# A change to a kernel

A Trainium2 kernel in Tile for eight cores. Each change is traced through the code before it is run; then its result is given, and at the end why.

## The inputs

From the reference program:

~~~python
kernel_name = 'mk_conv_preact_d2_conv_nhwc768_r4_8c146f'
_drawn_inputs = setup_float32
def setup_float32(seed: int=0):
    np.random.seed(seed)
    _w = jnp.asarray
    def _rec_inputs():
        import jax
        import jax.numpy as jnp
        _gk = jax.random.key(0)
        x = -0.0001538 + 1 * jax.random.normal(jax.random.fold_in(_gk, 1), (8, 32, 32, 192), jnp.float32)
        return x
    x = _rec_inputs()
    def _L0_conv_setup():
        import jax, jax.numpy as jnp
        import numpy as np
        DIM = 192
        NUM_HEADS = 12
        key = jax.random.key(0)
        k1, k2, k3 = jax.random.split(key, 3)
        x = jax.random.normal(k1, (8, 32, 32, DIM), dtype=jnp.float32)
        lim_qkv = float(np.sqrt(6.0 / (DIM + 3 * DIM)))
        lim_o = float(np.sqrt(6.0 / (DIM + DIM)))
        w_qkv = jax.random.uniform(k2, (DIM, 3 * DIM), jnp.float32, -lim_qkv, lim_qkv)
        w_o = jax.random.uniform(k3, (DIM, DIM), jnp.float32, -lim_o, lim_o)
        return {'x': x, 'w_qkv': w_qkv, 'w_o': w_o}
    _L0_conv_all = _L0_conv_setup()
    _L0_conv_in = {k: v for k, v in _L0_conv_all.items() if k in ('w_qkv', 'w_o')}
    del _L0_conv_all
    def _L1_conv_setup():
        import jax, jax.numpy as jnp
        import numpy as np
        DIM = 192
        NUM_BLOCKS = 4
        BLOCK = DIM // NUM_BLOCKS
        SCALE = 0.02
        def _block_mul(t, w):
            return jnp.einsum('...bd,bdk->...bk', t, w)
        key = jax.random.key(0)
        ks = jax.random.split(key, 7)
        x = jax.random.normal(ks[0], (8, 16, 16, DIM), dtype=jnp.float32)
        w1 = SCALE * jax.random.normal(ks[1], (2, NUM_BLOCKS, BLOCK, BLOCK), dtype=jnp.float32)
        b1 = SCALE * jax.random.normal(ks[2], (2, NUM_BLOCKS, BLOCK), dtype=jnp.float32)
        w2 = SCALE * jax.random.normal(ks[3], (2, NUM_BLOCKS, BLOCK, BLOCK), dtype=jnp.float32)
        b2 = SCALE * jax.random.normal(ks[4], (2, NUM_BLOCKS, BLOCK), dtype=jnp.float32)
        lim = 1.0 / np.sqrt(DIM)
        bias_w = jax.random.uniform(ks[5], (DIM, DIM), minval=-lim, maxval=lim, dtype=jnp.float32)
        bias_b = jax.random.uniform(ks[6], (DIM,), minval=-lim, maxval=lim, dtype=jnp.float32)
        return {'x': x, 'w1': w1, 'b1': b1, 'w2': w2, 'b2': b2, 'bias_w': bias_w, 'bias_b': bias_b}
    _L1_conv_all = _L1_conv_setup()
    _L1_conv_in = {k: v for k, v in _L1_conv_all.items() if k in ('w1', 'b1', 'w2', 'b2', 'bias_w', 'bias_b')}
    del _L1_conv_all
    return {'x': x, 'L0_conv_w_qkv': _L0_conv_in['w_qkv'], 'L0_conv_w_o': _L0_conv_in['w_o'], 'L1_conv_w1': _L1_conv_in['w1'], 'L1_conv_b1': _L1_conv_in['b1'], 'L1_conv_w2': _L1_conv_in['w2'], 'L1_conv_b2': _L1_conv_in['b2'], 'L1_conv_bias_w': _L1_conv_in['bias_w'], 'L1_conv_bias_b': _L1_conv_in['bias_b']}
def setup_float32(seed=0):
    import zlib
    import numpy as np
    out = dict(_drawn_inputs(seed))
    spreads = {}
    factors = {'L1_conv_w1': 3.392, 'L1_conv_b1': 8.0, 'L1_conv_w2': 2.739}
    for name, (base, spread) in spreads.items():
        noise = np.random.default_rng([zlib.crc32(name.encode()), seed]).standard_normal(out[name].shape)
        drawn = base * np.exp(spread * noise) if base else spread * noise
        out[name] = jnp.asarray(drawn.astype(out[name].dtype))
    for name, factor in factors.items():
        out[name] = (out[name] * factor).astype(out[name].dtype)
    return out
def setup_inputs():
    return {k: jnp.asarray(v).astype(jnp.bfloat16) for k, v in setup_float32(0).items()}
~~~

## The kernel

This version passes the check below.

~~~python
from collections import deque
import contextlib
import ml_dtypes
import numpy as np
import concourse.bass as bass
import concourse.tile as tile
from concourse import mybir
from concourse.libnrt import PhysicalAddress, get_dma_mask_from_physical, logical_to_physical_core_id
BF = mybir.dt.bfloat16
F32 = mybir.dt.float32
U32 = mybir.dt.uint32
ACT = mybir.ActivationFunctionType
ALU = mybir.AluOpType
RG = [list(range(8))]
PIECES = [(0, 0, 0, 64), (0, 0, 64, 128), (0, 1, 0, 128), (1, 0, 0, 128), (1, 1, 0, 64), (1, 1, 64, 128)]
SAFE = 240.0
def input_shard_spec():
    return {"x": (("core_a", "core_b", "hbm"), None, None, None)}
def _consts():
    p = np.arange(128)[:, None]
    a = np.arange(4)[None, :]
    tok = p * 4 + a
    h, w = tok // 32, tok % 32
    ke = np.arange(272)
    kh = np.concatenate([2 * (ke // 17), 2 * (ke // 17) + 1])
    kw = np.concatenate([ke % 17, ke % 17])
    th = 2 * np.pi * ((h[:, :, None] * kh + w[:, :, None] * kw) % 32) / 32.0
    fwd = np.concatenate([np.cos(th), -np.sin(th)], axis=2) / 32.0
    c = np.where((kw == 0) | (kw == 16), 1.0, 2.0) / 32.0
    thi = th.transpose(2, 1, 0).reshape(544, 512)
    ire = c[:, None] * np.cos(thi)
    iim = -c[:, None] * np.sin(thi)
    inv = np.zeros((128, 10, 512))
    for par in range(2):
        o = 272 * par
        for j in range(2):
            inv[:, 4 * par + j] = ire[o + j * 128:o + (j + 1) * 128]
            inv[:, 4 * par + 2 + j] = iim[o + j * 128:o + (j + 1) * 128]
        inv[64 * par:64 * par + 16, 8 + par] = ire[o + 256:o + 272]
        inv[64 * par + 32:64 * par + 48, 8 + par] = iim[o + 256:o + 272]
    bf = ml_dtypes.bfloat16
    g = np.kron(np.eye(16), np.ones((6, 6)) / 6144.0).astype(np.float32)
    blk = np.zeros((128, 6), np.float32)
    blk[:, 0:4] = np.kron(np.eye(4), np.ones((32, 1)))
    blk[0, 4] = blk[32, 4] = blk[64, 5] = blk[96, 5] = 1 / 6144.0
    return fwd.astype(bf), inv.astype(bf), g, blk
def kernel(tc, ins, outs):
    nc = tc.nc
    x = ins["x"]
    out = outs[0]
    fwd_np, inv_np, g_np, blk_np = _consts()
    fwd_d = nc.inline_tensor(fwd_np, name="c_fwd")
    inv_d = nc.inline_tensor(inv_np, name="c_inv")
    g_d = nc.inline_tensor(g_np, name="c_g")
    blk_d = nc.inline_tensor(blk_np, name="c_blk")
    V, S, P, T = nc.vector, nc.scalar, nc.gpsimd, nc.tensor
    W, NCH = 256, 4
    with contextlib.ExitStack() as es:
        es.enter_context(tc.manual_schedule(engines={mybir.EngineType.PE, mybir.EngineType.SP}))
        cst = es.enter_context(tc.sbuf_pool(name="cst", bufs=1))
        ppool = es.enter_context(tc.sbuf_pool(name="pp", bufs=12))
        wk = es.enter_context(tc.sbuf_pool(name="wk", bufs=2))
        dq = es.enter_context(tc.tile_pool(name="dq", bufs=1, space=bass.MemoryType.DRAM))
        xs = cst.tile([128, 2, 2, 2, 192], BF, name="xs")
        xv = x[:, :, :, :].flatten().rearrange("(s p a c) -> p s a c", s=2, p=128, a=4)
        for h, eng in ((0, nc.sync), (1, nc.scalar)):
            eng.dma_start(out=xs[:, h].rearrange("p s a c -> p s (a c)"), in_=xv[:, :, 2 * h:2 * h + 2].rearrange("p s a c -> p s (a c)"))
        def of_u(t, u):
            return t[:, u // 4, u % 2, (u // 2) % 2, :]
        warm = cst.tile([128, 512], BF, name="warm")
        V.memset(warm[:].bitcast(U32), 0)
        ident = cst.tile([128, 128], BF, name="ident")
        P.memset(ident[:], 1.0)
        P.affine_select(ident[:], ident[:], pattern=[[-1, 128]], compare_op=ALU.is_equal, fill=0.0, base=0, channel_multiplier=1)
        wqkv = cst.tile([96, 2, 576], BF, name="wqkv")
        nc.scalar.dma_start(out=wqkv[:], in_=ins["L0_conv_w_qkv"][:, :].rearrange("(a p) n -> p a n", p=96))
        blk = cst.tile([128, 6], F32, name="blk")
        nc.sync.dma_start(out=blk[:], in_=blk_d[:, :])
        gm = cst.tile([96, 96], F32, name="gm")
        nc.sync.dma_start(out=gm[:], in_=g_d[:, :])
        wo = cst.tile([96, 2, 192], BF, name="wo")
        nc.sync.dma_start(out=wo[:], in_=ins["L0_conv_w_o"][:, :].rearrange("(a p) n -> p a n", p=96))
        bw = cst.tile([96, 2, 192], BF, name="bw")
        nc.sync.dma_start(out=bw[:], in_=ins["L1_conv_bias_w"][:, :].rearrange("(a p) n -> p a n", p=96))
        w1bd = cst.tile([96, 2, 3, 96], BF, name="w1bd")
        w2bd = cst.tile([96, 2, 2, 96], BF, name="w2bd")
        wqp = cst.tile([96, 2, 12, 32], BF, name="wqp")
        wkp = cst.tile([96, 2, 12, 32], BF, name="wkp")
        V.memset(wkp[:].bitcast(U32), 0)
        V.memset(wqp[:].bitcast(U32), 0)
        ones = cst.tile([128, 32], BF, name="ones")
        V.memset(ones[:], 1.0)
        P.memset(w1bd[:].bitcast(U32), 0)
        P.memset(w2bd[:].bitcast(U32), 0)
        for hf in range(2):
            for b in range(2):
                sl = slice(48 * b, 48 * b + 48)
                nc.sync.dma_start(out=w1bd[sl, hf, 0:2, sl], in_=ins["L1_conv_w1"][:, 2 * hf + b, :, :].rearrange("r d k -> d r k"))
                nc.sync.dma_start(out=w2bd[sl, hf, :, sl], in_=ins["L1_conv_w2"][:, 2 * hf + b, :, :].rearrange("r d k -> d r k"))
        b1 = cst.tile([96, 2, 2], BF, name="b1")
        b2c = cst.tile([96, 2, 2], BF, name="b2c")
        for hf in range(2):
            nc.sync.dma_start(out=b1[:, :, hf:hf + 1], in_=ins["L1_conv_b1"][:, 2 * hf:2 * hf + 2, :].rearrange("r b k -> (b k) r").unsqueeze(2))
            nc.sync.dma_start(out=b2c[:, :, hf:hf + 1], in_=ins["L1_conv_b2"][:, 2 * hf:2 * hf + 2, :].rearrange("r b k -> (b k) r").unsqueeze(2))
        brow = cst.tile([97, 2, 2, 96], BF, name="brow")
        nc.sync.dma_start(out=brow[96:97, :, :, :], in_=ins["L1_conv_b2"][:, :, :].rearrange("r (h b) k -> h r (b k)", h=2).unsqueeze(0))
        bbrow = cst.tile([97, 192], BF, name="bbrow")
        nc.sync.dma_start(out=bbrow[96:97, :], in_=ins["L1_conv_bias_b"][:].unsqueeze(0))
        fwd = cst.tile([128, 4, 1088], BF, name="fwd")
        inv = cst.tile([128, 10, 512], BF, name="inv")
        for t in range(0, 4, 2):
            nc.sync.dma_start(out=fwd[:, t:t + 2, :], in_=fwd_d[:, t:t + 2, :])
        nc.sync.dma_start(out=inv[:], in_=inv_d[:, :, :])
        pid = nc.sync.partition_id()
        for hf in range(2):
            P.tensor_copy(wkp[:, hf, :, 0:16], wqkv[:, hf, 192:384].rearrange("p (h d) -> p h d", h=12))
        for hf in range(2):
            P.tensor_copy(wqp[:, hf, :, 0:16], wqkv[:, hf, 0:192].rearrange("p (h d) -> p h d", h=12))
        vaug = cst.tile([128, 8, 12, 17], BF, name="vaug")
        V.memset(vaug[:, :, :, 16:17], 1.0)
        mhalf = cst.tile([96, 2], F32, name="mhalf")
        P.memset(mhalf[:], -0.5)
        xT = cst.tile([96, 2, 1024], BF, name="xT")
        xn = cst.tile([96, 2, 1024], BF, name="xn")
        qT = cst.tile([128, 3, 1024], BF, name="qT")
        kT = cst.tile([128, 3, 1024], BF, name="kT")
        ats = [cst.tile([128, 2, 192], BF, name=f"at{c}") for c in range(NCH)]
        x1 = cst.tile([128, 8, 192], BF, name="x1")
        x1T = cst.tile([97, 2, 1024], BF, name="x1T")
        r1 = cst.tile([97, 2, 560], BF, name="r1")
        i1 = cst.tile([96, 2, 560], BF, name="i1")
        sums = cst.tile([96, 2, 2, NCH], F32, name="sums")
        def rstd_from(mean, ex2, name):
            var = wk.tile([96, 2], F32, name=f"var{name}", bufs=1)
            for hf in range(2):
                V.scalar_tensor_tensor(var[:, hf:hf + 1], mean[:, hf:hf + 1], mean[:, hf:hf + 1], ex2[:, hf:hf + 1], ALU.mult, ALU.subtract, reverse1=True)
            anchor["var"] = V.tensor_scalar(var[:], var[:], 0.0, 1e-5, ALU.max, ALU.add)
            rs = wk.tile([96, 2], F32, name=f"rs{name}", bufs=1)
            anchor["pow"] = P.tensor_tensor(rs[:], var[:], mhalf[:], ALU.pow)
            return rs
        anchor = {}
        def later(ins, name):
            tc.add_manual_dep(ins.ins, anchor[name].ins.name, mybir.DependencyInfo(mybir.DependencyClass.NoSync, mybir.DependencyReason.SCHED_ONLY))
        def qk_proj(dst, wp, g, c0, c1, ps, eng):
            n = c1 - c0
            for hf in range(2):
                T.matmul(ps[:, 0:n], wp[:, hf, 4 * g:4 * g + 4, :].rearrange("p h d -> p (h d)"), xn[:, hf, c0:c1], start=hf == 0, stop=hf == 1)
            if eng == 0:
                V.tensor_copy(dst[:, g, c0:c1], ps[:, 0:n])
            else:
                S.copy(dst[:, g, c0:c1], ps[:, 0:n])
        with tc.psum_pool(name="ps0", bufs=1) as ps0:
            tcols = (0, 256, 512, 1024)
            xTp = [ps0.tile([96, 2, tcols[i + 1] - tcols[i]], BF, name=f"xTp{i}") for i in range(3)]
            xsq = wk.tile([128, 2, 2, 2, 192], BF, name="xsq", bufs=1)
            for h in range(2):
                V.tensor_tensor(xsq[:, h], xs[:, h], xs[:, h], ALU.mult)
            sp = ps0.tile([128, 192], F32, name="sp")
            def col_sums(k, h):
                for a in range(2):
                    for s in range(2):
                        q = 2 * k + s
                        T.matmul(sp[32 * q:32 * q + 32, :], ones[:], (xs, xsq)[k][:, h, s, a, :], start=(h, a) == (0, 0), stop=(h, a) == (1, 1), tile_position=(0, 32 * q), skip_group_check=True)
            def tr(u):
                i = min(u // 2, 2)
                o = u * 128 - tcols[i]
                for hf in range(2):
                    T.transpose(xTp[i][:, hf, o:o + 128], of_u(xs, u)[:, hf * 96:(hf + 1) * 96], ident[:])
            col_sums(0, 0)
            tr(0)
            col_sums(0, 1)
            col_sums(1, 0)
            col_sums(1, 1)
            red = wk.tile([128, 32], F32, name="red", bufs=1)
            V.tensor_reduce(red[:], sp[:].rearrange("p (g c) -> p g c", c=6), mybir.AxisListType.X, ALU.add)
            redx = wk.tile([128, 32, 6], F32, name="redx", bufs=1)
            V.tensor_copy(redx[:], red[:].unsqueeze(2).broadcast_to([128, 32, 6]))
            tr(1)
            S.copy(xT[:, :, 0:256], xTp[0][:])
            tr(2)
            tr(3)
            S.copy(xT[:, :, 256:512], xTp[1][:])
            gp = ps0.tile([96, 2, 2], F32, name="gp")
            for hf in range(2):
                T.matmul(gp[:, hf, :], redx[:, 16 * hf:16 * hf + 16, :].rearrange("p g c -> p (g c)"), blk[:, 4:6], start=True, stop=True)
            for u in range(4, 8):
                tr(u)
            for hf in range(2):
                S.copy(xT[:, hf, 512:1024], xTp[2][:, hf, :])
            gs1 = wk.tile([96, 2, 2], F32, name="gs1", bufs=1)
            V.tensor_copy(gs1[:], gp[:])
            rs1 = rstd_from(gs1[:, :, 0], gs1[:, :, 1], "1")
            def normalize(c0, c1):
                return [V.tensor_scalar(xn[:, hf, c0:c1], xT[:, hf, c0:c1], gs1[:, hf, 0:1], rs1[:, hf:hf + 1], ALU.subtract, ALU.mult) for hf in range(2)]
            normalize(0, 256)
            wm = ps0.tile([128, 512], F32, name="wm")
            for _ in range(3):
                T.matmul(wm[:], warm[:, 0:128], warm[:], start=True, stop=True)
            kq = [ps0.tile([128, 256], F32, name=f"kq{i}") for i in range(2)]
            for hf in range(2):
                for i, w in enumerate((wkp, wqp)):
                    T.matmul(kq[i][:], w[:, hf, 0:4, :].rearrange("p h d -> p (h d)"), xn[:, hf, 0:256], start=hf == 0, stop=hf == 1)
            anchor["k"] = V.tensor_copy(kT[:, 0, 0:256], kq[0][:])
            S.copy(qT[:, 0, 0:256], kq[1][:])
            for c0, c1 in ((256, 512), (512, 1024)):
                for ins in normalize(c0, c1):
                    later(ins, "k")
        rcv, ys = {}, []
        setup = [P.memset(x1T[96:97, :, :].bitcast(U32), 0x3F803F80), P.memset(r1[0:96, :, 544:560], 0.0),
                 P.memset(r1[96:97, :, :].bitcast(U32), 0x3F803F80), P.memset(i1[:, :, 544:560], 0.0)]
        for h in range(2):
            ys.append(cst.tile([128, 2, 2, 192], BF, name=f"y{h}"))
            for s in range(2):
                rcv[h, s] = cst.tile([128, 7, 2, 192], BF, name=f"rcv{h}{s}")
                setup.append(P.memset(rcv[h, s][:].bitcast(U32), 0))
        for ins in setup:
            later(ins, "pow")
        part = cst.tile([96, 2, 4, 272], F32, name="part")
        pbf = cst.tile([96, 2, 4, 272], BF, name="pbf")
        xf = cst.tile([96, 2, 4, 272], BF, name="xf")
        w2cr = cst.tile([97, 2, 192], BF, name="w2cr")
        w2ci = cst.tile([96, 2, 192], BF, name="w2ci")
        bwT = cst.tile([96, 2, 192], BF, name="bwT")
        b1f = cst.tile([96, 2, 2], F32, name="b1f")
        psA = es.enter_context(tc.psum_pool(name="psA", bufs=1, reuse_waits="tile"))
        psM = es.enter_context(tc.psum_pool(name="psM", bufs=1, reuse_waits="tile"))
        def mbank(k):
            pool, tag = ((psM, "m"), (psA, "av"))[k]
            return pool.tile([128, 512], F32, name="mb", tag=tag)
        def v_proj(tp, k):
            ps = mbank(k)[:, 0:384].rearrange("p (t n) -> p t n", t=2)
            for i in range(2):
                t = 2 * tp + i
                for hf in range(2):
                    T.matmul(ps[:, i, :], xn[:, hf, t * 128:(t + 1) * 128], wqkv[:, hf, 384:576], start=hf == 0, stop=hf == 1)
            V.tensor_copy(vaug[:, 2 * tp:2 * tp + 2, :, 0:16], ps.rearrange("p t (h d) -> p t h d", h=12))
        def setup_w2(hf):
            def run():
                tp = psM.tile([96, 2, 96], BF, name="w2t", tag="m")
                for r in range(2):
                    T.transpose(tp[:, r, :], w2bd[:, hf, r, :], ident[0:96, 0:96])
                w2t = wk.tile([96, 2, 96], BF, name="w2ts", bufs=2)
                V.tensor_copy(w2t[:], tp[:])
                setup_state[hf] = w2t
            def run2():
                w2t = setup_state[hf]
                pp = psM.tile([97, 3, 96], F32, name="w2p", tag="m")
                T.matmul(pp[0:96, 0, :], w2t[:, 0, :], w2bd[:, hf, 1, :], start=True, stop=True)
                T.matmul(pp[0:96, 1, :], w2t[:, 1, :], w2bd[:, hf, 1, :], start=True, stop=True)
                T.matmul(pp[96:97, 2, :], b2c[:, 0, hf:hf + 1], w2bd[:, hf, 1, :], start=True, stop=True)
                later(V.tensor_copy(w2cr[0:96, hf, 0:96], w2bd[:, hf, 0, :]), "mm")
                V.tensor_copy(w2cr[0:96, hf, 96:192], pp[0:96, 0, :])
                later(V.tensor_scalar(w2ci[:, hf, 0:96], w2bd[:, hf, 1, :], -1.0, None, ALU.mult), "mm")
                V.tensor_tensor(w2ci[:, hf, 96:192], w2bd[:, hf, 0, :], pp[0:96, 1, :], ALU.subtract)
                later(V.tensor_copy(w2cr[96:97, hf, 0:96], brow[96:97, hf, 0, :]), "mm")
                V.tensor_tensor(w2cr[96:97, hf, 96:192], pp[96:97, 2, :], brow[96:97, hf, 1, :], ALU.add)
            return [run, run2]
        setup_state = {}
        def setup_misc():
            later(V.tensor_scalar(w1bd[:, :, 2, :], w1bd[:, :, 1, :], -1.0, None, ALU.mult), "mm")
            later(V.tensor_copy(b1f[:], b1[:]), "mm")
            bp = psM.tile([96, 2, 192], BF, name="bwt", tag="m")
            for ci in range(2):
                for oi in range(2):
                    T.transpose(bp[:, ci, oi * 96:(oi + 1) * 96], bw[:, oi, ci * 96:(ci + 1) * 96], ident[0:96, 0:96])
            V.tensor_copy(bwT[:], bp[:])
        order = [(c, g) for c in range(NCH) for g in range(3)]
        qkmax = cst.tile([128, 2, 3, 4], F32, name="qkmax")
        guard = {}
        def guard_abs(i, t, g, h, after):
            ins = V.tensor_reduce(qkmax[:, i, g, h:h + 1], t[:, g, h * 256:(h + 1) * 256], mybir.AxisListType.X, ALU.max, apply_absolute_value=True)
            tc.add_manual_dep(ins.ins, after.ins.name, mybir.DependencyInfo(mybir.DependencyClass.NoSync, mybir.DependencyReason.SCHED_ONLY))
        def guard_flag():
            qk = wk.tile([128, 2, 3], F32, name="qk", bufs=1)
            V.tensor_reduce(qk[:], qkmax[:], mybir.AxisListType.X, ALU.max)
            bnd = wk.tile([128, 3], F32, name="bnd", bufs=1)
            V.tensor_tensor(bnd[:], qk[:, 0, :], qk[:, 1, :], ALU.mult)
            bp = mbank(0)
            for g in range(3):
                T.matmul(bp[0:1, 4 * g:4 * g + 4], bnd[:, g:g + 1], blk[:, 0:4], start=True, stop=True)
            top = wk.tile([1, 1], F32, name="top", bufs=1)
            V.tensor_reduce(top[:], bp[0:1, 0:12], mybir.AxisListType.X, ALU.max)
            flag = wk.tile([1, 1], U32, name="flag", bufs=1)
            V.tensor_scalar(flag[:], top[:], SAFE, None, ALU.is_le)
            guard["safe"] = nc.values_load(flag[0:1, 0:1], min_val=0, max_val=1, skip_runtime_bounds_check_because="a comparison gives 0 or 1")
        banks = [(c, g, kp, j) for c, g in order for kp in range(4) for j in range(4)]
        tiles = [banks[i:i + 3] for i in range(0, len(banks), 3)]
        NT = len(tiles)
        ptiles = {}
        avp = {}
        fills = deque()
        def fill(cost, fn):
            fills.append((cost, fn))
        def post_norm(c, g, av):
            rc = wk.tile([128, 2, 4, 1], F32, name="rc")
            V.reciprocal(rc[:], av[:, :, :, 16:17])
            o = ats[c][:, :, 64 * g:64 * g + 64].rearrange("p q (j d) -> p q j d", j=4)
            V.tensor_tensor(o, av[:, :, :, 0:16], rc[:].broadcast_to([128, 2, 4, 16]), ALU.mult)
        def post_tr(c, at):
            atp = psM.tile([96, 2, W], BF, name="atp", tag="m")
            for hf in range(2):
                for q in range(2):
                    T.transpose(atp[:, hf, q * 128:(q + 1) * 128], at[:, q, hf * 96:(hf + 1) * 96], ident[:])
            aT = wk.tile([96, 2, W], BF, name="aT")
            V.tensor_copy(aT[:], atp[:])
            return aT
        def post_x1(c, aT, q, k=0):
            xp = mbank(k)[:, 0:192]
            for hf in range(2):
                T.matmul(xp, aT[:, hf, q * 128:(q + 1) * 128], wo[:, hf, :], start=hf == 0, stop=hf == 1)
            V.tensor_tensor(x1[:, 2 * c + q, :], xp, of_u(xs, 2 * c + q), ALU.add)
        def post_xeo(c):
            xeo = wk.tile([128, 2, 192], BF, name="xeo")
            V.tensor_tensor(xeo[:, 0, :], x1[:, 2 * c, :], x1[:, 2 * c + 1, :], ALU.add)
            anchor["xeo"] = V.tensor_tensor(xeo[:, 1, :], x1[:, 2 * c, :], x1[:, 2 * c + 1, :], ALU.subtract)
            return xeo
        def post_x1T(c, aT, oh, k=0):
            xtp = mbank(k)[0:96, 0:W]
            for hf in range(2):
                T.matmul(xtp, wo[:, hf, oh * 96:(oh + 1) * 96], aT[:, hf, :], start=hf == 0, stop=hf == 1)
            cs = slice(c * W, (c + 1) * W)
            V.scalar_tensor_tensor(x1T[0:96, oh, cs], xtp, 0.0, xT[:, oh, cs], ALU.add, ALU.add, accum_out=sums[:, oh, 0, c:c + 1])
            sq = wk.tile([96, W], BF, name="sqs")
            V.scalar_tensor_tensor(sq[:], x1T[0:96, oh, cs], 0.0, x1T[0:96, oh, cs], ALU.add, ALU.mult, accum_out=sums[:, oh, 1, c:c + 1])
        def post_dft(cs, xeos, hf, f):
            dp = psM.tile([96, 272], F32, name="dp", tag="m")
            for n, (c, xeo) in enumerate(zip(cs, xeos)):
                T.matmul(dp[:], xeo[:, f % 2, hf * 96:(hf + 1) * 96], fwd[:, c, f * 272:(f + 1) * 272], start=n == 0, stop=n == len(cs) - 1)
            if cs[0] == 0:
                V.tensor_copy(part[:, hf, f, :], dp[:])
            else:
                V.tensor_tensor(pbf[:, hf, f, :], dp[:], part[:, hf, f, :], ALU.add)
        xeos = {}
        def queue_post(c, at):
            st = xeos[c] = {}
            fill(430, lambda: st.update(aT=post_tr(c, at)))
            fill(320, lambda: post_x1(c, st["aT"], 0))
            fill(320, lambda: (post_x1(c, st["aT"], 1), st.update(xeo=post_xeo(c))))
            fill(430, lambda: post_x1T(c, st["aT"], 0))
            fill(430, lambda: post_x1T(c, st["aT"], 1))
            if c == 0:
                return
            cs = (0, 1) if c == 1 else (c,)
            for hf in range(2):
                for f in range(4):
                    fill(230 * len(cs), lambda hf=hf, f=f: post_dft(cs, [xeos[k]["xeo"] for k in cs], hf, f))
        ps_scores = contextlib.ExitStack()
        psS = ps_scores.enter_context(tc.psum_pool(name="psS", bufs=2, reuse_waits="tile"))
        if True:
            def emit_scores(i):
                ps = psS.tile([128, 3, 512], F32, name="sps", tag="s")
                for k in range(2):
                    for b, (c, g, kp, j) in enumerate(tiles[i]):
                        r = slice(32 * j, 32 * j + 16)
                        kt = 2 * kp + k
                        T.matmul(ps[:, b, k * W:(k + 1) * W], kT[r, g, kt * 128:(kt + 1) * 128], qT[r, g, c * W:(c + 1) * W], start=True, stop=True, tile_position=(32 * j, 0))
                pt = ppool.tile([128, 3, 2, W], BF, name="pt", tag="pt")
                S.activation(pt[:].rearrange("p a k w -> p (a k w)"), ps[:].rearrange("p a w -> p (a w)"), ACT.Exp, scale=0.25)
                ptiles[i] = pt
            def emit_av(unit):
                i, b, (c, g, kp, j) = unit
                if (kp, j) == (0, 0):
                    avp[c, g] = mbank(1)[:, 0:136].rearrange("p (q h d) -> p q h d", q=2, h=4)
                for k in range(2):
                    for q in range(2):
                        anchor["mm"] = T.matmul(avp[c, g][:, q, j, :], ptiles[i][:, b, k, q * 128:(q + 1) * 128], vaug[:, 2 * kp + k, 4 * g + j, :],
                                 start=(kp, j, k, q) == (0, 0, 0, 0), stop=(kp, j, k, q) == (3, 3, 1, 1), skip_group_check=True)
                if (kp, j) == (3, 3) and (c, g) != order[-1]:
                    post_norm(c, g, avp[c, g])
                    if g == 2 and c < NCH - 1:
                        queue_post(c, ats[c])
                    return False
                return True
            def safe_attention():
                q_d = dq.tile([12, 8, 16, 128], BF, name="q_d")
                k_d = dq.tile([12, 16, 1024], BF, name="k_d")
                v_d = dq.tile([12, 8, 128, 17], BF, name="v_d")
                a_d = dq.tile([12, 8, 128, 16], BF, name="a_d")
                for h in range(12):
                    r = slice(32 * (h % 4), 32 * (h % 4) + 16)
                    nc.sync.dma_start(out=q_d[h].rearrange("u d t -> d u t"), in_=qT[r, h // 4, :].rearrange("d (u t) -> d u t", u=8))
                    nc.sync.dma_start(out=k_d[h], in_=kT[r, h // 4, :])
                    nc.sync.dma_start(out=v_d[h].rearrange("u t d -> t u d"), in_=vaug[:, :, h, :])
                kh = wk.tile([16, 1024], BF, name="kh", bufs=1)
                vh = wk.tile([128, 8, 17], BF, name="vh", bufs=1)
                qh = wk.tile([16, 128], BF, name="qh", bufs=1)
                with tc.For_i(0, 12) as h:
                    nc.sync.dma_start(out=kh[:], in_=k_d[bass.ds(h, 1)].rearrange("o d t -> (o d) t"))
                    nc.sync.dma_start(out=vh[:], in_=v_d[bass.ds(h, 1)].rearrange("o u t d -> t (o u) d"))
                    with tc.For_i(0, 8) as u:
                        nc.sync.dma_start(out=qh[:], in_=q_d[bass.ds(h, 1), bass.ds(u, 1)].rearrange("o z d t -> (o z d) t"))
                        ps = x1b
                        for k in range(2):
                            T.matmul(ps[k][:], qh[:], kh[:, k * 512:(k + 1) * 512], start=True, stop=True)
                        nmx = wk.tile([128, 1], F32, name="nmx")
                        mx = wk.tile([128, 2], F32, name="mx")
                        for k in range(2):
                            V.tensor_reduce(mx[:, k:k + 1], ps[k][:], mybir.AxisListType.X, ALU.max)
                        V.tensor_reduce(nmx[:], mx[:], mybir.AxisListType.X, ALU.max)
                        V.tensor_scalar(nmx[:], nmx[:], -0.25, None, ALU.mult)
                        pe = wk.tile([128, 1024], BF, name="pe", bufs=1)
                        for k in range(2):
                            S.activation(pe[:, k * 512:(k + 1) * 512], ps[k][:], ACT.Exp, scale=0.25, bias=nmx[:])
                        tp = mbank(0)[:].bitcast(BF)
                        for kt in range(8):
                            T.transpose(tp[:, kt * 128:(kt + 1) * 128], pe[:, kt * 128:(kt + 1) * 128], ident[:])
                        pT = wk.tile([128, 1024], BF, name="pT", bufs=1)
                        V.tensor_copy(pT[:], tp)
                        av = mbank(0)
                        for kt in range(8):
                            T.matmul(av[:, 0:17], pT[:, kt * 128:(kt + 1) * 128], vh[:, kt, :], start=kt == 0, stop=kt == 7)
                        ri = wk.tile([128, 1], F32, name="ri")
                        V.reciprocal(ri[:], av[:, 16:17])
                        oh = wk.tile([128, 16], BF, name="oh")
                        V.tensor_scalar(oh[:], av[:, 0:16], ri[:], None, ALU.mult)
                        nc.sync.dma_start(out=a_d[bass.ds(h, 1), bass.ds(u, 1)].rearrange("o z t d -> (o z t) d"), in_=oh[:])
                for c in range(NCH):
                    for q in range(2):
                        nc.sync.dma_start(out=ats[c][:, q, :].rearrange("t (h d) -> t h d", h=12), in_=a_d[:, 2 * c + q, :, :].rearrange("h t d -> t h d"))
                for c in range(NCH - 1):
                    queue_post(c, ats[c])
                while fills:
                    fills.popleft()[1]()
                c, g = order[-1]
                V.tensor_copy(avp[c, g][:, :, :, 0:16], ats[c][:, :, 64 * g:64 * g + 64].rearrange("p q (j d) -> p q j d", j=4))
                V.memset(avp[c, g][:, :, :, 16:17], 1.0)
                preload(0)
            units = [(kT, wkp, 0, o) for o in (256, 512, 768)] + [(qT, wqp, 1, 0)] + [(kT, wkp, 1, o) for o in (0, 256, 512, 768)]
            units += [None] * 4 + [(qT, wqp, 2, 0)] + [(kT, wkp, 2, o) for o in (0, 256, 512, 768)]
            units += [(qT, wqp, g, o) for o in (256, 512, 768) for g in range(3)]
            units = deque(units)
            n_unit = [0, 0]
            def proj_unit():
                u, k = units.popleft(), n_unit[0] % 2
                n_unit[0] += 1
                if u is None:
                    v_proj(n_unit[1], k)
                    n_unit[1] += 1
                else:
                    d, w, g, o = u
                    qk_proj(d, w, g, o, o + 256, mbank(k), 0)
            fill(430, setup_misc)
            for hf in range(2):
                for fn in setup_w2(hf):
                    fill(250, fn)
            riders = deque((i, t, g, h) for i, t in enumerate((qT, kT)) for g in range(3) for h in range(4))
            avq = deque()
            for i in range(NT):
                emit_scores(i)
                avq.extend((i, b, u) for b, u in enumerate(tiles[i]))
                if units:
                    if i < 2:
                        T.matmul(mbank(1)[:], warm[:, 0:128], warm[:], start=True, stop=True)
                    for _ in range(min(3, len(units))):
                        proj_unit()
                    continue
                ready = sum(t <= i - 2 for t, _, _ in avq)
                cost = fills[0][0] if fills and ready <= 14 else 0
                n = (690 - cost) // 108
                while n > 0 and avq and avq[0][0] <= i - 2:
                    n -= 1
                    if not emit_av(avq.popleft()):
                        break
                if cost:
                    fills.popleft()[1]()
                if i >= 14 and riders:
                    guard_abs(*riders.popleft(), anchor["mm"])
                    if not riders:
                        fills.appendleft((100, guard_flag))
            ps_scores.close()
            psT = es.enter_context(tc.psum_pool(name="psT", bufs=6, reuse_waits="tile"))
            def tbank():
                return psT.tile([128, 512], F32, name="tb", tag="t")
            pieces = [(hf, f) for f in (0, 2, 1, 3) for hf in range(2)]
            dps = {}
            def preload(k):
                hf, f = pieces[k]
                T.matmul(dps[k][0:96, 0:272], ident[0:96, 0:96], pbf[:, hf, f, :], start=True, stop=True)
            while fills:
                fills.popleft()[1]()
            while avq[0][0] < NT - 1:
                emit_av(avq.popleft())
            for k in range(3):
                dps[k] = tbank()
            for _ in range(2):
                T.matmul(dps[0][:], warm[:, 0:128], warm[:], start=True, stop=True)
            preload(0)
            while avq:
                emit_av(avq.popleft())
            c = NCH - 1
            xtb, x1b = tbank(), [tbank(), tbank()]
            with tc.If(guard["safe"] == 0, name="guard"):
                safe_attention()
            for q in range(2):
                T.matmul(x1b[q][:, 0:192], ident[:], of_u(xs, 2 * (NCH - 1) + q), start=True, stop=True)
            post_norm(*order[-1], avp[order[-1]])
        aT = post_tr(c, ats[c])
        dps[3] = mbank(1)
        for k in range(1, 4):
            preload(k)
        cs = slice(c * W, (c + 1) * W)
        for oh in range(2):
            for hf in range(2):
                T.matmul(xtb[0:96, oh * W:(oh + 1) * W], wo[:, hf, oh * 96:(oh + 1) * 96], aT[:, hf, :], start=hf == 0, stop=hf == 1)
        for q in range(2):
            for hf in range(2):
                T.matmul(x1b[q][:, 0:192], aT[:, hf, q * 128:(q + 1) * 128], wo[:, hf, :], start=False, stop=hf == 1, skip_group_check=True)
        for oh in range(2):
            anchor["x1T"] = V.scalar_tensor_tensor(x1T[0:96, oh, cs], xtb[0:96, oh * W:(oh + 1) * W], 0.0, xT[:, oh, cs], ALU.add, ALU.add, accum_out=sums[:, oh, 0, c:c + 1])
        for q in range(2):
            S.copy(x1[:, 2 * c + q, :], x1b[q][:, 0:192])
        xeo = wk.tile([128, 2, 192], BF, name="xeo")
        for par, op in enumerate((ALU.add, ALU.subtract)):
            later(V.tensor_tensor(xeo[:, par, :], x1[:, 2 * c, :], x1[:, 2 * c + 1, :], op), "x1T")
        for oh in range(2):
            sq = wk.tile([96, W], BF, name="sqs")
            anchor["sq"] = S.activation(sq[:], x1T[0:96, oh, cs], ACT.Square, accum_out=sums[:, oh, 1, c:c + 1])
        wmb = mbank(0)
        for _ in range(2):
            T.matmul(wmb[:], warm[:, 0:128], warm[:], start=True, stop=True)
        w1s = cst.tile([96, 2, 3, 96], BF, name="w1s")
        bwTs = cst.tile([97, 2, 192], BF, name="bwTs")
        dc = wk.tile([96, 2, 1], F32, name="dc", bufs=1)
        def dft_last(k):
            hf, f = pieces[k]
            if k not in dps:
                dps[k] = tbank()
                preload(k)
            T.matmul(dps[k][0:96, 0:272], xeo[:, f % 2, hf * 96:(hf + 1) * 96], fwd[:, c, f * 272:(f + 1) * 272], start=False, stop=True, skip_group_check=True)
        def dft_read(k):
            hf, f = pieces[k]
            lo = 1 if f == 0 else 0
            if k in (4, 6, 7):
                later(V.tensor_copy(xf[:, hf, f, lo:], dps[k][0:96, lo:272]), "var")
            else:
                later(S.copy(xf[:, hf, f, lo:], dps[k][0:96, lo:272]), "sq")
            if f == 0:
                V.tensor_copy(dc[:, hf, :], dps[k][0:96, 0:1])
        for k in range(2):
            dft_last(k)
            dft_read(k)
        gp2 = mbank(0)[0:96, 0:16]
        T.matmul(gp2, gm[:], sums[:].rearrange("p a b c -> p (a b c)"), start=True, stop=True)
        gs2 = wk.tile([96, 2, 2], F32, name="gs2", bufs=1)
        V.tensor_reduce(gs2[:].rearrange("p a b -> p (a b)"), gp2.rearrange("p (ab c) -> p ab c", c=NCH), mybir.AxisListType.X, ALU.add)
        rs2 = rstd_from(gs2[:, :, 0], gs2[:, :, 1], "2")
        for k in range(2, 8):
            dft_last(k)
            dft_read(k)
        for hf in range(2):
            V.tensor_scalar(w1s[:, hf, :, :], w1bd[:, hf, :, :], rs2[:, hf:hf + 1], None, ALU.mult)
        later(V.scalar_tensor_tensor(xf[:, :, 0, 0:1], gs2[:, :, 0:1], -32.0, dc[:], ALU.mult, ALU.add), "var")
        mneg = wk.tile([96, 2], BF, name="mneg", bufs=1)
        later(V.tensor_scalar(mneg[:], gs2[:, :, 0:1].rearrange("p a b -> p (a b)"), -1.0, None, ALU.mult), "var")
        for hf in range(2):
            V.tensor_scalar(bwTs[0:96, hf, :], bwT[:, hf, :], rs2[:, hf:hf + 1], None, ALU.mult)
        def mlp1(par, hf):
            fs = slice(272 * par, 272 * par + 272)
            rp = tbank()[0:96, 0:272]
            T.matmul(rp, w1s[:, hf, 0, :], xf[:, hf, par, :], start=True, stop=False)
            T.matmul(rp, w1s[:, hf, 2, :], xf[:, hf, 2 + par, :], start=False, stop=True)
            S.activation(r1[0:96, hf, fs], rp, ACT.Relu, bias=b1f[:, 0, hf:hf + 1])
            ip = tbank()[0:96, 0:272]
            T.matmul(ip, w1s[:, hf, 1, :], xf[:, hf, par, :], start=True, stop=False)
            T.matmul(ip, w1s[:, hf, 0, :], xf[:, hf, 2 + par, :], start=False, stop=True)
            V.tensor_scalar(i1[:, hf, fs], ip, b1f[:, 1, hf:hf + 1], 0.0, ALU.add, ALU.max)
        Y = cst.tile([128, 9, 192], BF, name="Y")
        def mlp2(par, j):
            fs = slice(272 * par + j * 128, 272 * par + (j + 1) * 128)
            yp = tbank()[:, 0:384].rearrange("p (h n) -> p h n", h=2)
            for hf in range(2):
                T.matmul(yp[:, hf, :], r1[:, hf, fs], w2cr[:, hf, :], start=True, stop=False)
                T.matmul(yp[:, hf, :], i1[:, hf, fs], w2ci[:, hf, :], start=False, stop=True)
            ypv = yp.rearrange("p h (r c) -> p h r c", r=2)
            S.copy(Y[:, 4 * par + j, :].rearrange("p (h c) -> p h c", h=2), ypv[:, :, 0, :])
            V.tensor_copy(Y[:, 4 * par + 2 + j, :].rearrange("p (h c) -> p h c", h=2), ypv[:, :, 1, :])
        def mlp2_rest():
            yp = tbank()[:, 0:192].rearrange("p (h c) -> p h c", h=2)
            for par in range(2):
                fs = slice(272 * par + 256, 272 * par + 288)
                for ri in range(2):
                    q = 64 * par + 32 * ri
                    for hf in range(2):
                        T.matmul(yp[q:q + 32, hf, :], r1[:, hf, fs], w2cr[:, hf, 96 * ri:96 * ri + 96], start=True, stop=False, tile_position=(0, q))
                        T.matmul(yp[q:q + 32, hf, :], i1[:, hf, fs], w2ci[:, hf, 96 * ri:96 * ri + 96], start=False, stop=True, tile_position=(0, q))
            S.copy(Y[:, 8, :].rearrange("p (h c) -> p h c", h=2), yp)
        bx = cst.tile([128, 4, 2, 192], F32, name="bx")
        bps = {}
        def residual(a, bank):
            bp = bank[:, 0:384].rearrange("p (s n) -> p s n", s=2)
            for s in range(2):
                T.matmul(bp[:, s, :], ident[:], x1[:, 2 * a + s, :], start=s == 0, stop=False, skip_group_check=True)
            return bp
        def bias_tile(a):
            bp = bps.get(a)
            if bp is None:
                bp = residual(a, tbank())
            for s in range(2):
                ts = slice((2 * a + s) * 128, (2 * a + s + 1) * 128)
                T.matmul(bp[:, s, :], x1T[0:96, 0, ts], bwTs[0:96, 0, :], start=False, stop=False, skip_group_check=True)
                T.matmul(bp[:, s, :], x1T[0:97, 1, ts], bwTs[0:97, 1, :], start=False, stop=s == 1, skip_group_check=True)
            S.copy(bx[:, a, :, :], bp)
        bps[0] = residual(0, mbank(1))
        bps[1] = residual(1, mbank(0))
        mlp1(0, 0)
        mlp1(0, 1)
        rowp = tbank()
        for hf in range(2):
            T.matmul(rowp[96:97, 0:192], mneg[:, hf:hf + 1], bwTs[0:96, hf, :], start=hf == 0, stop=hf == 1)
        V.tensor_tensor(bwTs[96:97, 1, :], rowp[96:97, 0:192], bbrow[96:97, :], ALU.add)
        mlp1(1, 0)
        mlp1(1, 1)
        bias_tile(0)
        mlp2(0, 0)
        mlp2(0, 1)
        mlp2(1, 0)
        mlp2(1, 1)
        mlp2_rest()
        bias_tile(1)
        def inv_tile(a):
            ts = slice(a * 128, (a + 1) * 128)
            ep, op = tbank()[:, 0:192], tbank()[:, 0:192]
            for par, ps in ((0, ep), (1, op)):
                for j in range(4):
                    T.matmul(ps, inv[:, 4 * par + j, ts], Y[:, 4 * par + j, :], start=j == 0, stop=False)
                T.matmul(ps, inv[:, 8 + par, ts], Y[:, 8, :], start=False, stop=True)
            t = wk.tile([128, 2, 192], F32, name="t")
            def finish(s):
                ins = V.tensor_tensor(t[:, s, :], ep, bx[:, a, s, :], ALU.add)
                if s == 1 and a % 2 == 1:
                    later(ins, 0)
                ins = V.tensor_tensor(ys[a // 2][:, s, a % 2, :], t[:, s, :], op, (ALU.add, ALU.subtract)[s])
                if a % 2 == 1:
                    anchor[s] = ins
                return ins
            finish(0)
            return finish
        for a in range(4):
            fin = inv_tile(a)
            if a % 2 == 0:
                fin0 = fin
            else:
                for f in (fin0, fin):
                    later(f(1), 0)
            if 0 < a < 3:
                bias_tile(a + 1)
        ov = out[:, :, :, :].flatten().rearrange("(r s p a c) -> p r s a c", r=8, s=2, p=128, a=4)
        with tc.collective(replica_groups=RG, shared_outs=[r[:] for r in rcv.values()], sems=len(PIECES)) as cc:
            for arm in tc.SwitchCoreId([mybir.EngineType.Pool]):
                rank = arm.logical % 8
                base = arm.logical - rank
                p0 = logical_to_physical_core_id(base, arm.node_id_4)
                if rank:
                    pa = PhysicalAddress.from_phys(p0, node_id=arm.node_id_4)
                    mask = get_dma_mask_from_physical(int(arm) % 128, p0)
                    for i, (h, s, q0, q1) in enumerate(PIECES):
                        cc.remote_dma(rcv[h, s][q0:q1, rank - 1].rearrange("p a c -> p (a c)"), ys[h][q0:q1, s].rearrange("p a c -> p (a c)"),
                                      remote_sem=cc.sems[i], pid=pa.pnc, routing_id=pa.rid, dma_engine_mask=mask)
                else:
                    cc.wait_entry_barrier(synchronizes=[r[:] for r in rcv.values()])
                    tot = sum(bin(get_dma_mask_from_physical(logical_to_physical_core_id(base + r, arm.node_id_4), p0)).count("1") for r in range(1, 8))
                    for i, (h, s, q0, q1) in enumerate(PIECES):
                        cc.wait_inc(cc.sems[i], tot, acquire=[rcv[h, s][q0:q1]])
            def own(h):
                for s in range(2):
                    nc.sync.dma_start(out=ov[:, 0, s, 2 * h:2 * h + 2, :], in_=ys[h][:, s], cond=pid == 0)
            own(0)
            for i, (h, s, q0, q1) in enumerate(PIECES):
                nc.sync.dma_start(out=ov[q0:q1, 1:8, s, 2 * h:2 * h + 2, :], in_=rcv[h, s][q0:q1], cond=pid == 0)
                if i == 1:
                    own(1)
~~~

## The check

Each version is built for the chip and then run in the instruction-level simulator with its race detector on. The run must end, and the outputs must be finite and agree with the reference within bounds. A version can fail by a data race, a semaphore race, a deadlock, NaN or inf, wrong values, a read of memory that it has not written, or a refusal by the build. The simulator fills memory that was never written with NaN and refuses most reads of bytes that still belong to an earlier tile. Tile gives a tile its slot at its first write; tiles of one tag take their slots in the order in which the code first writes them, while other ready work may be reordered; a deadlock over slots is found when the kernel is built.

## Change 1, to the kernel above

~~~diff
--- before.py
+++ after.py
@@ -58,7 +58,7 @@
     with contextlib.ExitStack() as es:
         es.enter_context(tc.manual_schedule(engines={mybir.EngineType.PE, mybir.EngineType.SP}))
         cst = es.enter_context(tc.sbuf_pool(name="cst", bufs=1))
-        ppool = es.enter_context(tc.sbuf_pool(name="pp", bufs=12))
+        ppool = es.enter_context(tc.sbuf_pool(name="pp", bufs=15))
         wk = es.enter_context(tc.sbuf_pool(name="wk", bufs=2))
         dq = es.enter_context(tc.tile_pool(name="dq", bufs=1, space=bass.MemoryType.DRAM))
         xs = cst.tile([128, 2, 2, 2, 192], BF, name="xs")
@@ -193,9 +193,6 @@
             def normalize(c0, c1):
                 return [V.tensor_scalar(xn[:, hf, c0:c1], xT[:, hf, c0:c1], gs1[:, hf, 0:1], rs1[:, hf:hf + 1], ALU.subtract, ALU.mult) for hf in range(2)]
             normalize(0, 256)
-            wm = ps0.tile([128, 512], F32, name="wm")
-            for _ in range(3):
-                T.matmul(wm[:], warm[:, 0:128], warm[:], start=True, stop=True)
             kq = [ps0.tile([128, 256], F32, name=f"kq{i}") for i in range(2)]
             for hf in range(2):
                 for i, w in enumerate((wkp, wqp)):
@@ -425,10 +422,12 @@
                 V.tensor_copy(avp[c, g][:, :, :, 0:16], ats[c][:, :, 64 * g:64 * g + 64].rearrange("p q (j d) -> p q j d", j=4))
                 V.memset(avp[c, g][:, :, :, 16:17], 1.0)
                 preload(0)
-            units = [(kT, wkp, 0, o) for o in (256, 512, 768)] + [(qT, wqp, 1, 0)] + [(kT, wkp, 1, o) for o in (0, 256, 512, 768)]
-            units += [None] * 4 + [(qT, wqp, 2, 0)] + [(kT, wkp, 2, o) for o in (0, 256, 512, 768)]
-            units += [(qT, wqp, g, o) for o in (256, 512, 768) for g in range(3)]
-            units = deque(units)
+            def k_units(g, *blocks):
+                return [(kT, wkp, g, 256 * b) for b in blocks]
+            def q_units(b, *groups):
+                return [(qT, wqp, g, 256 * b) for g in groups]
+            units = deque(k_units(0, 1, 2, 3) + q_units(0, 1) + k_units(1, 0, 1) + [None] + k_units(1, 2, 3) + [None]
+                          + q_units(0, 2) + k_units(2, 0) + [None] + k_units(2, 1) + [None] + k_units(2, 2, 3))
             n_unit = [0, 0]
             def proj_unit():
                 u, k = units.popleft(), n_unit[0] % 2
@@ -439,31 +438,38 @@
                 else:
                     d, w, g, o = u
                     qk_proj(d, w, g, o, o + 256, mbank(k), 0)
+            due = deque(zip((16, 21, 26, 32, 36, 39, 42, 45, 48), [u for b in range(1, NCH) for u in q_units(b, 0, 1, 2)]))
             fill(430, setup_misc)
             for hf in range(2):
                 for fn in setup_w2(hf):
                     fill(250, fn)
-            riders = deque((i, t, g, h) for i, t in enumerate((qT, kT)) for g in range(3) for h in range(4))
+            riders = deque((i, t, g, h) for i, t in ((1, kT), (0, qT)) for h in range(4) for g in range(3))
             avq = deque()
+            room = 200
             for i in range(NT):
                 emit_scores(i)
                 avq.extend((i, b, u) for b, u in enumerate(tiles[i]))
                 if units:
-                    if i < 2:
-                        T.matmul(mbank(1)[:], warm[:, 0:128], warm[:], start=True, stop=True)
-                    for _ in range(min(3, len(units))):
+                    room += 690
+                    while units and room >= (430 if units[0] else 640):
+                        room -= 430 if units[0] else 640
                         proj_unit()
                     continue
                 ready = sum(t <= i - 2 for t, _, _ in avq)
-                cost = fills[0][0] if fills and ready <= 14 else 0
+                fn, cost = None, 0
+                if due and (due[0][0] <= i + 2 or not fills and ready <= 14):
+                    (_, (d, w, g, o)), cost = due.popleft(), 430
+                    fn = lambda: qk_proj(d, w, g, o, o + 256, mbank(0), 0)
+                elif fills and ready <= 14:
+                    cost, fn = fills.popleft()
                 n = (690 - cost) // 108
                 while n > 0 and avq and avq[0][0] <= i - 2:
                     n -= 1
                     if not emit_av(avq.popleft()):
                         break
-                if cost:
-                    fills.popleft()[1]()
-                if i >= 14 and riders:
+                if fn:
+                    fn()
+                if riders and i >= 14 and len(riders) > len(due):
                     guard_abs(*riders.popleft(), anchor["mm"])
                     if not riders:
                         fills.appendleft((100, guard_flag))
~~~

### Trace

1. Hunks in order.
 - `pp` goes from `bufs=12` to `bufs=15`: SBUF tag `pt`.
 - The tile `wm` and its three warm matmuls leave `ps0`.
 - The `units` list is rebuilt through `k_units`/`q_units`: 17 entries instead of 26, without the nine q blocks 1 to 3.
 - `due` is added, with nine deadlines for those q blocks. `riders` now takes kT first, then qT, with h outside g.
 - The loop paces projections by `room`, drops the warm matmuls into `mbank(1)` for i < 2, picks `due` or a fill, and gates riders by `len(riders) > len(due)`.

2. Space. One `pt` slot is 3·2·256·2 = 3072 B per partition, so growth is 9216 B. Summing `cst` gives about 128.3 KB (largest: rcv 21504, inv 10240, fwd 8704, part 8704). `pp` is 46080 and `wk` about 20 KB. The total is near 194 to 195 thousand bytes, against the roughly 208 KiB (212992 B) that the Trainium skill's SBUF page leaves usable. The margin is about 18 KB, far more than 5 KiB.

3. PSUM after losing `wm`. `ps0` holds xTp0, xTp1, xTp2, sp, gp, kq0 and kq1: seven banks. Later pools hold psA 1, psM 1 and psS 2·3 = 8 banks. No read of `wm` exists, and `warm` still has other readers. Nothing waited on the `wm` matmuls by name.

4. Does anything rely on the removed zeros in `mbank(1)`? Each `mbank` call makes a new tile. In `emit_av` the first matmul has `start` at (0,0,0,0), which clears the bits of the whole bank on all four quadrants. Later columns therefore overwrite first and then add, as the PSUM page describes. `post_norm` reads `av[:, :, :, 0:17]`, and all 136 columns are written. No dependence remains.

5. Are projections written before the scores that read them? Room starts at 200, plus 690 per trip; q and k units cost 430, v units 640.
 - i=0: 890, k0b1 and k0b2, 30 left.
 - i=1: 720, k0b3, 290.
 - i=2: 980, q(0,1) and k1b0, 120.
 - i=3: 810, k1b1, 380.
 - i=4: 1070, v0 and k1b2, 0.
 - i=5: 690, k1b3, 260.
 - i=6: 950, v1, 310.
 - i=7: 1000, q(0,2) and k2b0, 140.
 - i=8: 830, v2, 190.
 - i=9: 880, k2b1, 450.
 - i=10: 1140, v3 and k2b2, 70.
 - i=11: 760, k2b3, and `units` is empty.

6. Needs against that table, with bank index 3i to 3i+2 in tile i. Tile 1 (banks 3,4,5) reaches kp 1, which is block 1, emitted in trip 0. Tile 2 (bank 8) needs block 2, from trip 0; tile 4 needs block 3, from trip 1. Tile 5 (banks 16,17) needs q(0,1) and k1b0, from trip 2; tile 6 k1b1, trip 3; tile 8 k1b2, trip 4; tile 9 k1b3, trip 5. Tile 10 (bank 32) needs q(0,2) and k2b0, trip 7; tile 12 k2b1, trip 9; tile 13 k2b2, trip 10; tile 14 k2b3, trip 11. Every write is recorded before its read, so Tile makes a read-after-write edge. All of `vaug` is emitted by trip 10; the first AV comes in trip 12.

7. The `due` blocks. `due[0][0] <= i + 2` fires for 16 at i=14, and (1,0) starts at bank 48, tile 16. Deadline 21 fires at i=19 for tile 21; 26 at 24 for tile 26; 32 at 30 for tile 32; 36 at 34 for tile 37; 39 at 37 for 42; 42 at 40 for 48; 45 at 43 for 53; 48 at 46 for 58. Distances between deadlines are at least three trips, so one pop a trip suffices. An earlier pop by the other branch only helps.

8. Python names. `(_, (d, w, g, o)), cost = due.popleft(), 430` unpacks (deadline, 4-tuple) and the cost. The lambda reads d, w, g, o late, but `fn()` runs in the same trip. The other closures take g, hf and f as parameters, defaults or locals, so the new kernel-level names shadow nothing they need.

9. Could 15 `pt` slots deadlock? PE order is manual. AV starts only at i=12, with tiles 0 to 12 live. The activation of tile i needs tile i−15 free, and scores of tile i+2 wait for that activation through the two `psS` slots. Units emitted:
 - i=12: 6, i=13: 12, i=14: 14 (cost 430, n=2).
 - i=15: 16 (break at the end of (0,0)).
 - 16: 22, 17: 28, 18: 32 (break), 19: 34, 20: 40, 21: 46, 22: 48 (break).
 - 23: 54, 24: 56, 25: 62, 26: 64.
Tile 14 is the fifteenth tile and fits without any release. Tile 15 needs units 0–2, emitted in trip 12; tile 16 needs 3–5, also trip 12; tile 19 needs tile 4 (12–14), trip 15; tile 26 needs tile 11 (33–35), emitted by trip 20. With 12 slots this pacing would be tight; with 15 it clears.

10. Later backlog. Fills run only at ready ≤ 14, else six units go per trip against three produced. A forced `due` adds at most one unit to the backlog. Trips 27 to 36 give 68, 72, 76, 78, 80, 82, 85, 87, 93, 96. Ready stays below about 20 units, roughly seven tiles plus the two newest: under 15. Unit 143, which queues post 2, is therefore emitted well before trip 63, so `while fills` drains it ahead of the final AV loop.

11. Bank sharing. Due projections use `mbank(0)`, tag `m`, while the open AV group holds tag `av`. Fills consume each `m` tile within themselves: `setup_w2` keeps only the SBUF `w2t` between its two parts. The V copy out of `m` depends on matmuls earlier in PE order, so no cycle forms.

12. Riders. The order is 12 kT entries, then qT h=0 (3), then h=1..3. kT is complete after trip 11, before trip 14. qT entry number 15+k is met with 9−k riders left, so the gate demands `len(due)` < 9−k: at least k+1 q blocks popped, exactly including block k. `fn()` precedes `guard_abs`, so qT is written before the reduction. `due` empties by i=46, riders by about 47, and `guard_flag` enters `fills` before the drain, so `guard["safe"]` exists at `tc.If`. All 24 columns of `qkmax` are then written. `anchor["mm"]` exists from trip 12, ahead of `setup_misc` at trip 26.

13. Weighing. No fault was met. The riskiest new accesses are the qT blocks read by riders and scores after late projection. They are closed by `len(riders) > len(due)` and `due[0][0] <= i + 2`; slot pressure is closed by `bufs=15`. What remains is the unseen builder's ordering of V work. The forecast is that the version passes.

Verdict before the run: it passes the check (chance of passing: 90 in 100).

### Result

The version passed the check.

## Why change 1 passed

A near version read memory that it had not written, or went out of bounds:

~~~text
concourse.bass_interp.WorkerFailure: Worker process crashed during simulation: 1 (exit code 1), 2 (exit code 1), 3 (exit code 1), 4 (exit code 1), 5 (exit code 1), 6 (exit code 1), 7 (exit code 1), 8 (exit code 1)
Worker 1 raised RuntimeError: Attempt to read data for sbuf tensor qT_170 (id: 29) accessed memory that's uninitialized
(The other workers' errors are in this exception's `raised`, and on stderr.)
~~~

From that version to this one:

~~~diff
--- before.py
+++ after.py
@@ -439,12 +439,10 @@
                     d, w, g, o = u
                     qk_proj(d, w, g, o, o + 256, mbank(k), 0)
-            for b in range(1, NCH):
-                for d, w, g, o in q_units(b, 0, 1, 2):
-                    fill(430, lambda d=d, w=w, g=g, o=o: qk_proj(d, w, g, o, o + 256, mbank(0), 0))
+            due = deque(zip((16, 21, 26, 32, 36, 39, 42, 45, 48), [u for b in range(1, NCH) for u in q_units(b, 0, 1, 2)]))
             fill(430, setup_misc)
             for hf in range(2):
                 for fn in setup_w2(hf):
                     fill(250, fn)
-            riders = deque((i, t, g, h) for i, t in enumerate((qT, kT)) for g in range(3) for h in range(4))
+            riders = deque((i, t, g, h) for i, t in ((1, kT), (0, qT)) for h in range(4) for g in range(3))
             avq = deque()
             room = 200
@@ -459,5 +457,10 @@
                     continue
                 ready = sum(t <= i - 2 for t, _, _ in avq)
-                cost = fills[0][0] if fills and ready <= 14 else 0
+                fn, cost = None, 0
+                if due and (due[0][0] <= i + 2 or not fills and ready <= 14):
+                    (_, (d, w, g, o)), cost = due.popleft(), 430
+                    fn = lambda: qk_proj(d, w, g, o, o + 256, mbank(0), 0)
+                elif fills and ready <= 14:
+                    cost, fn = fills.popleft()
                 n = (690 - cost) // 108
                 while n > 0 and avq and avq[0][0] <= i - 2:
@@ -465,7 +468,7 @@
                     if not emit_av(avq.popleft()):
                         break
-                if cost:
-                    fills.popleft()[1]()
-                if i >= 14 and riders:
+                if fn:
+                    fn()
+                if riders and i >= 14 and len(riders) > len(due):
                     guard_abs(*riders.popleft(), anchor["mm"])
                     if not riders:
~~~

The easiest place to break was the nine late q blocks: tiles 16 to 63 and the guard's `qT` riders read columns that the projection phase no longer writes.

What holds: `due[0][0] <= i + 2` emits the block for deadline 16 in trip 14, before `emit_scores(16)`. `len(riders) > len(due)` admits qT entry 15+k only once k+1 blocks are popped, and `fn()` stands before `guard_abs`.

The near version put those blocks in `fills`, which ran only at `ready <= 14`. In trip 14, 13 tiles are eligible: 39 units less 12 emitted leaves 27. In trip 15 it is 42−16 = 26. No fill runs. Its riders took qT first, h innermost, from i=14, so the one in trip 15 reads `qT[:, 0, 256:512]` unwritten, and tile 16's scores read the same block next. The message names `qT` as uninitialized; likely the rider met it first, but it does not name the instruction. The deciding rule comes from code and message together: a read needs its write earlier in the code, since a dependency is taken from earlier accesses.

On a chip. No chip run of this version is shown, and a pass in the simulator leaves that open.

The trace in hindsight. Step 12 decided it, with step 7: the rider gate and the deadlines put every q block before its readers. Recounting the room table, the tile needs, the unit counts of trips 12 to 36 and the deadlines gives the trace's numbers. In step 12 `due` empties in trip 46 and the last rider also goes in trip 46, within its "about 47". The run settles step 13's open doubt about the builder's ordering of Vector work, and step 9's doubt about slot pressure, for the simulator and build. Steps 2 and 10 are estimates in part; nothing contradicts them.

To carry over. When producer work moves into a queue that is drained by backlog, count the trip in which each block is emitted against the trip of its first reader, including side readers such as range checks.
